# A change to a kernel

A Trainium2 kernel in raw Bass. Each change is traced through the code before it is run; then its result is given, and at the end why.

## The inputs

The reference program's inputs, by name, type and shape:

~~~text
x: float32 [12500, 256]
src: int32 [200000]
dst: int32 [200000]
edge_weight: float32 [200000]
L0_gnn_W: float32 [256, 256]
L0_gnn_b: float32 [256]
L0_gnn_W1: float32 [256, 256]
L0_gnn_b1: float32 [256]
L0_gnn_W2: float32 [256, 256]
L0_gnn_b2: float32 [256]
L0_mix_w_qkv: float32 [256, 768]
L0_mix_b_qkv: float32 [768]
L0_mix_kln_g: float32 [32]
L0_mix_kln_b: float32 [32]
L0_mix_vln_g: float32 [32]
L0_mix_vln_b: float32 [32]
L0_mix_w1: float32 [256, 256]
L0_mix_b1: float32 [256]
L0_mix_w2: float32 [256, 256]
L0_mix_b2: float32 [256]
L0_ffn_gamma: float32 [256]
L0_ffn_beta: float32 [256]
L0_ffn_Wr: float32 [256, 8]
L0_ffn_br: float32 [8]
L0_ffn_W1: float32 [8, 256, 512]
L0_ffn_b1: float32 [8, 512]
L0_ffn_W2: float32 [8, 512, 256]
L0_ffn_b2: float32 [8, 256]
~~~

## The kernel

This version passes the check below. Parts that the changes do not touch are left out, as marked.

~~~python
from contextlib import ExitStack
import concourse.bass as bass
from concourse import mybir
P = 128
N_NODES, D, N_EDGES = 12500, 256, 200000
HEADS, HEADC = 8, 32
N_EXPERTS, HIDDEN = 8, 512
EPS = 1e-5
DC = D // P
HC = HIDDEN // P
BLOCKS = -(-N_NODES // P)
assert BLOCKS % 2 == 0
# ... lines 13 to 15 left out
assert EDGE_COLS * P >= N_EDGES
STEP_TILES = 16
STEPS = 104
TILES = STEPS * STEP_TILES
TILES_USED = N_EDGES // P + BLOCKS
assert TILES >= TILES_USED
FIRST_PAIR = 56
assert all(STEP_TILES * min(FIRST_PAIR + i, STEPS) * BLOCKS >= 2 * (i + 1) * TILES_USED for i in range(PAIRS))
DST_BITS = 14
SPARE = 6
assert ((1 << DST_BITS) - NODES) % (SPARE * P) == 0 and NODES < 1 << DST_BITS and SPARE * D <= TILES
GRANULE_BITS = 3
GRANULE = 1 << GRANULE_BITS
LOT = 28
# ... lines 30 to 32 left out
assert LOT <= PLACE_ROW
LOW_BLOCKS, HIGH_BLOCKS, SIDE_BY_SIDE = 8, 16, 2
HIST_ROWS, HIST_COLS = SIDE_BY_SIDE * HIGH_BLOCKS, SIDE_BY_SIDE * LOW_BLOCKS
HIST_LOTS = 512 // HIST_COLS
HIST_BANKS = -(-(EDGE_COLS // LOT) // HIST_LOTS)
assert LOW_BLOCKS * HIGH_BLOCKS >= BLOCKS and LOT % SIDE_BY_SIDE == 0 and HIST_BANKS == 2
# ... lines 39 to 45 stand in the diff
NOWHERE = 1 << 17
RANK_COLS = 512 // BLOCKS
RANK_BANKS = -(-LOT // RANK_COLS)
assert LOTS * LOT == EDGE_COLS and LOTS % 4 == 0 and GROUPS_OUT * GRANULE * P < SAME and SLOTS_OUT % 2 == 0
assert PIECES * SLOTS_OUT <= 512 and RANK_BANKS <= 6 and TILES * P < GRANULE * NOWHERE // 2 and LOTS <= P // 2
assert NODES <= 1 << DST_BITS
BANKS_BY_ACT = 3
SIDES = 2
SIDE = LOT // SIDES
assert SIDE * SIDES == LOT
STAGES = 4
assert BLOCKS % 4 == 2 and BLOCKS // 4 + 1 < LOTS // 2 - 1 and STAGES == EARLY_CHUNK
RING = 4
BIAS_PIECES = 3
assert STEPS <= P and STEPS % 2 == 0 and STEPS >= BLOCKS and STEP_TILES % (2 * RING) == 0
# ... lines 61 to 65 left out
assert sum(PARTS) == BLOCKS
PART_FROM = (0, PARTS[0])
LOGIT_BLOCKS = -(-BLOCKS * N_EXPERTS // D)
assert PARTS[0] >= 2 * LOGIT_BLOCKS and LOGIT_BLOCKS % 2 == 0
# ... lines 70 to 88 left out
F32, I32, BF16 = mybir.dt.float32, mybir.dt.int32, mybir.dt.bfloat16
ALU = mybir.AluOpType
ACT = mybir.ActivationFunctionType
AX = mybir.AxisListType
# ... lines 93 to 97 left out
def gps_layer(nc, A, out):
    with ExitStack() as whole:
# ... lines 100 to 102 left out
        def sem(name):
            k.sems.append(nc.alloc_semaphore(name=name))
            return k.sems[-1]
# ... lines 106 to 109 left out
        k.sem, k.phase_done = sem, phase_done
        k.sb = lambda name, shape, dt=F32, ctx=whole: ctx.enter_context(nc.sbuf_tensor(name, shape, dt))
        k.ps = lambda name, shape, ctx: ctx.enter_context(nc.psum_tensor(name, shape, F32))
# ... lines 113 to 151 left out
            k.acc = k.sb("acc", [P, BLOCKS, D], F32, sums)
# ... lines 153 to 169 left out
            k.recs = k.sb("recs", [P, TILES + STEP_TILES, 2], I32, kv_consts)
# ... lines 171 to 194 left out
    s.pieces = lent(PIECES * EDGE_COLS // 2, BF16).rearrange("p (v n) -> p v n", v=PIECES)
    s.counts = lent(LOTS * BLOCKS // 2, BF16).rearrange("p (k b) -> p k b", b=BLOCKS)
    s.before = lent(LOT * P // 2, BF16).rearrange("p (c e) -> p c e", e=P)
# ... lines 198 to 212 left out
def same_block(dve, s, buf, lot):
    return dve.tensor_tensor(
        s.same[:, buf, :, :].rearrange("p c (b two) -> p c b two", two=2),
        s.iota_b[:, 0:BLOCKS].rearrange("p (b two) -> p b two", two=2).unsqueeze(1).to_broadcast([P, LOT, BLOCKS // 2, 2]),
        s.block2[:, bass.ds(lot * LOT, LOT), :].unsqueeze(2).to_broadcast([P, LOT, BLOCKS // 2, 2]), ALU.is_equal)
def setup(k, s):
    nc, A = k.nc, k.A
    with ExitStack() as ctx:
        sb = lambda name, shape, dt=F32: k.sb(name, shape, dt, ctx)
        lent = s.lent
        s.taken = s.scratch_from
# ... lines 224 to 230 stand in the diff
        gcn_b1 = sb("gcn_b1", [P, DC])
        wqkv = sb("wqkv", [P, DC, 3 * D])
        bqkv = sb("bqkv", [1, 3 * D])
# ... lines 234 to 301 left out
        src_in, dst_in, ew_in, small_in, big_in = (k.sem(n) for n in ("src_in", "dst_in", "ew_in", "small_in", "big_in"))
# ... lines 303 to 312 left out
        piece_cast = k.sem("piece_cast")
# ... lines 314 to 317 left out
        with nc.Block() as block:
            @block.sync
            def _(sp):
                sp.dma_start(src, A["src"]).then_inc(src_in, 16)
                sp.dma_start(dst, A["dst"]).then_inc(dst_in, 16)
                sp.dma_start(ew, A["ew"]).then_inc(ew_in, 16)
                for to, w in ((gcn_W, A["gnn_W"]), (gcn_W1, A["gnn_W1"]), (wqkv, A["w_qkv"]), (k.gcn_w2, A["gnn_W2"]),
                              (k.mix_w1, A["mix_w1"]), (k.mix_w2, A["mix_w2"])):
                    sp.dma_start(to[:, :, :], rows(w)).then_inc(big_in, 16)
# ... lines 327 to 338 left out
                with nc.allow_non_contiguous_dma(reason="rows of 98 words, two for each lot"):
# ... lines 340 to 344 left out
                sp.wait_ge(zeroed, 144 + 16 * len(range(NODES, 1 << DST_BITS, SPARE * P)))
            @block.scalar
            def _(act):
                with nc.allow_non_contiguous_dma(reason="columns of a few hundred words"):
                    for to, b in ((gcn_b, A["gnn_b"]), (gcn_b1, A["gnn_b1"]), (k.mix_b1, A["mix_b1"])):
                        act.dma_start(to[:, :], col(b)).then_inc(small_in, 16)
# ... lines 351 to 355 left out
                    for j, v in enumerate((A["vln_g"], A["vln_b"])):
                        for h in range(HEADS_PER_CHUNK):
                            act.dma_start(k.kv_gb[h * HEADC:(h + 1) * HEADC, j:j + 1],
                                          v.rearrange("(e o) -> e o", o=1)).then_inc(small_in, 16)
                    for c in range(DC):
                        for h in range(HEADS_PER_CHUNK):
# ... lines 362 to 373 stand in the diff
                    act.activation(hist[:, g * HIST_LOTS:g * HIST_LOTS + n, :].rearrange("p k b -> p (k b)"),
                                   ps_cnt[g][0:HIST_ROWS, 0:n * HIST_COLS], ACT.Copy).then_inc(cnt_copied, 1)
                for w, to in enumerate((gcn_WT, k.wqT)):
                    act.wait_ge(wT_ready, w + 1)
                    act.activation(to[:, :, :], psW[:, :, 0:D], ACT.Copy).then_inc(wT_copied, 1)
                act.wait_ge(folded, 1)
                act.activation(k.gcn_w[:, :, :], psO[:, :].rearrange("p (c n) -> p c n", c=DC),
                               ACT.Copy).then_inc(fold_copied, 1)
                act.wait_ge(turned_done, 1)
                act.activation(place_rows[:, :, :],
                               ps_cnt[3][0:LOTS, 0:2 * P].rearrange("p (j b) -> p j b", j=2)[:, :, 0:BLOCKS],
                               ACT.Copy).then_inc(rows_cast, 1)
# ... lines 386 to 417 left out
            def _(dve):
                pairs = lambda a: a.rearrange("p (n two) -> p n two", two=2)
                def two_lots_of(i):
                    h = i % 2
                    part = slice(2 * LOT * i, 2 * LOT * (i + 1))
                    start_after(dve, hist_done, i - 1)
                    for at, of, count, made in ((at_high, high2, HIGH_BLOCKS, pair_high), (at_low, low2, LOW_BLOCKS, pair_low)):
                        shape = [P, 2 * LOT, count // 2, 2]
                        dve.tensor_tensor(at[:, h, :, :].rearrange("p c (b two) -> p c b two", two=2),
                                          pairs(s.iota_b[:, 0:count]).unsqueeze(1).to_broadcast(shape),
                                          of[:, part, :].unsqueeze(2).to_broadcast(shape), ALU.is_equal).then_inc(made, 1)
# ... lines 429 to 437 left out
                def rows_before():
                    dve.wait_ge(const_cast, 7)
                    dve.tensor_scalar(is_block[:, :], row[:, :], float(BLOCKS - 2), None, ALU.is_lt).then_inc(const_cast, 1)
                    dve.tensor_scalar(far[:, :], row[:, :], float(PLACE_ROW) - 2.5, -float(P), ALU.is_gt, ALU.mult).then_inc(before_step, 1)
# ... lines 442 to 459 left out
                def centred_weights():
# ... lines 461 to 466 left out
                    for c in range(DC):
                        for t in range(2):
                            dve.tensor_reduce(kv_mean[:, c, t, :], view[:, c, 1 + t, :, :], AX.X, ALU.add).then_inc(centred, 1)
                    bview = bqkv[:, :].rearrange("p (h t e) -> p t h e", t=3, e=HEADC)
                    for t in range(2):
                        dve.tensor_reduce(b_mean[:, t, :], bview[:, 1 + t, :, :], AX.X, ALU.add).then_inc(centred, 1)
# ... lines 473 to 488 left out
                dve.tensor_scalar(block_i, src, 10, None, ALU.arith_shift_right).then_inc(split_done, 1)
                dve.tensor_scalar(tmp_i, src, 7, LOW_BLOCKS - 1, ALU.arith_shift_right, ALU.bitwise_and).then_inc(split_done, 1)
                dve.wait_ge(split_done, 2)
                dve.tensor_copy(high2, block_i.unsqueeze(2).to_broadcast([P, EDGE_COLS, 2])).then_inc(split_done, 1)
                dve.tensor_copy(low2, tmp_i.unsqueeze(2).to_broadcast([P, EDGE_COLS, 2])).then_inc(split_done, 1)
# ... lines 494 to 500 left out
                dve.tensor_scalar(block_i, src, 7, None, ALU.arith_shift_right).then_inc(split_done, 1)
                two_lots_of(2)
                dve.wait_ge(split_done, 5)
# ... lines 504 to 534 stand in the diff
                two_lots_of(22)
                rows_of_totals()
                for i in range(23, LOTS // 2):
# ... lines 538 to 545 left out
                dve.tensor_tensor(ahead[:, :], upto[:, :], total[:, :], ALU.subtract).then_inc(offs, 1)
                dve.tensor_scalar(edges_i[:, :], upto[:, LOTS - 1:LOTS], float(P - 1), None, ALU.add).then_inc(offs, 1)
# ... lines 548 to 551 left out
                dve.tensor_scalar(odd_i[:, :], ahead_i[:, :], GRANULE - 1, None, ALU.bitwise_and).then_inc(offs, 1)
# ... lines 553 to 565 left out
                dve.tensor_scalar(run3_i[:, :], run_i[:, :], float(GRANULE - 1), None, ALU.add).then_inc(offs, 1)
# ... lines 567 to 574 left out
                dve.tensor_scalar(start32[:, :], ps_cnt[1][:, 64:65], float(P // GRANULE), None, ALU.mult).then_inc(offs, 1)
                dve.tensor_copy(first_run[:, :], ps_cnt[1][:, 0:LOTS]).then_inc(offs, 1)
                dve.wait_ge(offs, 17)
                dve.tensor_tensor(where[:, :], quarter_i[:, :], first_run[:, :], ALU.subtract).then_inc(offs, 1)
# ... lines 579 to 585 left out
                dve.tensor_scalar(place_part_i[:, 0, :], place_i[:, :], -64, None, ALU.bitwise_and).then_inc(offs, 1)
                dve.tensor_scalar(place_part_i[:, 1, :], place_i[:, :], 63, None, ALU.bitwise_and).then_inc(offs, 1)
# ... lines 588 to 595 left out
                dve.tensor_tensor(diff_rest[:, :], half_diff[:, :], s.step_diff[:, :, 0], ALU.subtract).then_inc(offs, 1)
# ... lines 597 to 599 left out
                dve.tensor_tensor(diff_rest2[:, :], diff_rest[:, :], s.step_diff[:, :, 1], ALU.subtract).then_inc(offs, 1)
# ... lines 601 to 676 left out
def sort_edges(k, s):
# ... lines 678 to 680 left out
    with ctx:
# ... lines 682 to 693 left out
        high_i = sb("sort_high_i", [P, LOT], I32)
        low_i = sb("sort_low_i", [P, LOT], I32)
# ... lines 696 to 698 left out
        rec = sb("sort_rec", [P, 2, SLOTS_OUT, 2])
# ... lines 700 to 707 left out
        OUT = ps_out[:, 0:PIECES * SLOTS_OUT].rearrange("p (v s) -> p v s", v=PIECES)
# ... lines 709 to 718 left out
        BY_DVE = RANK_BANKS - BANKS_BY_ACT
        COLS_BY_ACT = RANK_COLS * BANKS_BY_ACT
        REDUCED_CREDIT, PICK_CREDIT, ONE, TWO, VALUED_CREDIT = BY_DVE, COLS_BY_ACT, 1, 2, 2 * SIDES
# ... lines 722 to 736 left out
        with nc.Block() as block:
            @block.sync
            def _(sp):
                for n in range(0, BLOCKS, STAGES):
                    count = min(STAGES, BLOCKS - n)
                    for u, at in enumerate(k.naturals(sp, n, count)):
                        start_after(sp, squared, n + u + 1 - STAGES)
                        sp.dma_start(k.x_early[:, u:u + 1, :], x_blocks[:, bass.ds(at, 1), :]).then_inc(staged[u], 16)
                    if 0 < n <= EARLY_CHUNK * (EARLY_CHUNKS - 1):
                        for u, at in enumerate(k.naturals(sp, n, EARLY_CHUNK)):
                            sp.dma_start(k.x_early[:, n + u:n + u + 1, :], x_blocks[:, bass.ds(at, 1), :]).then_inc(early_in, 16)
                for u, at in enumerate(k.naturals(sp, 0, EARLY_CHUNK)):
                    sp.wait_ge(squared, BLOCKS)
                    sp.dma_start(k.x_early[:, u:u + 1, :], x_blocks[:, bass.ds(at, 1), :]).then_inc(early_in, 16)
                sp.wait_ge(early_in, 16 * EARLY_CHUNK * EARLY_CHUNKS)
# ... lines 752 to 758 stand in the diff
                        pool.indirect_dma_start(
                            out=k.granules[h], out_offset=bass.IndirectOffsetOnAxis(addr[:, h, g:g + 1], 0),
                            in_=rec[:, h, g * GRANULE:(g + 1) * GRANULE, :].rearrange("p s w -> p (s w)"), in_offset=None,
# ... lines 762 to 766 left out
            def _(act):
                act.wait_ge(own_made, 1)
                def picks(n, h):
                    act.wait_ge(q_done, n + ONE)
# ... lines 771 to 778 left out
                def keep_counts(n, h):
                    act.wait_ge(counted, n + 1)
                    act.activation(s.counts[0:LOT, bass.ds(n, 1), :], COUNTED[h].unsqueeze(1), ACT.Copy).then_inc(cnt_kept, 1)
                keep_counts(0, 0)
                picks(0, 0)
                def moments(n, h, i):
# ... lines 785 to 789 left out
                    act.activation(of_two[:, 0, 0:2], sums[:, :], ACT.Copy, scale=-1.0 / D).then_inc(meaned, 1)
# ... lines 791 to 795 left out
                    act.activation(k.moments[:, bass.ds(n - 1, 1), :], of_two[:, :, :], ACT.Copy).then_inc(stored, 1)
                def body(n, h, i, left, with_x=False):
                    act.wait_ge(valued_done, SIDES * (n - 1) + VALUED_CREDIT)
                    for side in range(SIDES):
                        act.activation(piece2[:, h, side, :, :, :],
                                       s.pieces[:, :, bass.ds(n * LOT + side * SIDE, SIDE)].unsqueeze(3).to_broadcast(
                                           [P, PIECES, SIDE, 2]), ACT.Copy).then_inc(piece2_done, 1)
                    act.wait_ge(moved_done, n - 1 + TWO)
# ... lines 804 to 820 left out
            def _(dve):
                dve.memset(own[:, :], -SAME).then_inc(own_made, 1)
                dve.sem_inc(reduced, REDUCED_CREDIT)
# ... lines 824 to 830 stand in the diff
                        c = cols(g)
                        dve.wait_ge(ranked, BY_DVE * n + g - BANKS_BY_ACT + 1)
                        dve.tensor_reduce(q[:, c.start:c.stop],
                                          ps_rank[g][:, 0:BLOCKS * len(c)].rearrange("p (c b) -> p c b", b=BLOCKS),
                                          AX.X, ALU.max).then_inc(reduced, 1)
# ... lines 836 to 838 left out
                    dve.wait_ge(q_done, n + 1 + ONE)
                    dve.tensor_scalar(lane_i[:, :], q_i[:, :], GRANULE_BITS, P - 1, ALU.arith_shift_right,
                                      ALU.bitwise_and).then_inc(split_done, 1)
                    dve.tensor_scalar(high_i[:, :], q_i[:, :], 7, GROUP_MASK, ALU.arith_shift_right,
                                      ALU.bitwise_and).then_inc(split_done, 1)
                    dve.tensor_scalar(low_i[:, :], q_i[:, :], GRANULE - 1, None, ALU.bitwise_and).then_inc(split_done, 1)
                    dve.wait_ge(split_done, 3 * n + 3)
                    dve.tensor_tensor(slot_i[:, :], high_i[:, :], low_i[:, :], ALU.bitwise_or).then_inc(slot_done, 1)
# ... lines 847 to 849 left out
                def routes(n, h):
                    dve.wait_ge(lane2_done, n + 1)
                    dve.tensor_tensor(in_lane[:, h, :, :].rearrange("p c (l two) -> p c l two", two=2),
# ... lines 853 to 856 left out
                    dve.tensor_tensor(in_slot[:, :, :].rearrange("p c (s two) -> p c s two", two=2),
# ... lines 858 to 861 left out
                    for side in range(SIDES):
                        dve.wait_ge(piece2_done, SIDES * n + side + 1)
                        dve.tensor_tensor(
                            valued[:, h, side, :, :, :].rearrange("p v c (s two) -> p v c s two", two=2),
                            in_slot[:, side * SIDE:(side + 1) * SIDE, :].rearrange("p c (s two) -> p c s two", two=2).unsqueeze(
                                1).to_broadcast([P, PIECES, SIDE, SLOTS_OUT // 2, 2]),
                            piece2[:, h, side, :, :, :].unsqueeze(3).to_broadcast([P, PIECES, SIDE, SLOTS_OUT // 2, 2]),
                            ALU.mult).then_inc(valued_done, 1)
                def lift(n):
                    dve.wait_ge(moved_done, n + 1 + TWO)
                    dve.tensor_reduce(moved[:, :], MOVED, AX.X, ALU.add).then_inc(shifted, 1)
                def leave(n, h, i):
                    start_after(dve, scattered[h], SCATTERS * i)
# ... lines 875 to 881 stand in the diff
                positions(0)
                def body(n, h, i, left):
# ... lines 884 to 892 left out
            def _(pe):
                pe.sem_inc(moved_done, TWO)
                def count(n, h):
                    pe.wait_ge(same_done, n + 1)
                    start_after(pe, shifted, n - 1 + ONE)
# ... lines 898 to 918 left out
                def moves(n, h):
                    pe.wait_ge(passed_done, n + 1)
                    pe.wait_ge(shifted, n + ONE)
                    for g in range(GROUPS_OUT):
                        last = pe.matmul(MOVED[:, g, :], passed[:, h, g * P:(g + 1) * P],
                                         s.step_diff[:, bass.ds(n, 1), 0:3][:, 0, :], start=True, stop=True)
# ... lines 925 to 931 stand in the diff
                            pe.wait_ge(valued_done, SIDES * n + side + 1 + VALUED_CREDIT)
                        last = pe.matmul(OUT, in_lane[:, h, c, :], valued[:, h, side, :, at, :], start=(c == 0),
# ... lines 934 to 945 left out
def degrees_rows_table(k):
    nc, A = k.nc, k.A
    TRIPS = TILES // P
    GROUP = P // 2
# ... lines 950 to 956 left out
    HIGH, LOW = P // 32, 32
# ... lines 958 to 964 left out
    with ExitStack() as ctx:
        sb = lambda name, shape, dt=F32: k.sb(name, shape, dt, ctx)
        lent = k.acc[:, BLOCKS - 2 * TRIPS:, :].rearrange("p (r g) w -> p r g w", r=2)
        by_tile = [lent[:, r, :, :] for r in range(2)]
        rest = by_tile[0].rearrange("p g w -> p (g w)")[:, 0:TILES]
        rest2 = by_tile[0].rearrange("p g w -> p (g w)")[:, TILES:2 * TILES]
        numbers_from, bias_from = BLOCKS - 3 * TRIPS, BLOCKS - 3 * TRIPS - 11
        numbers = k.acc[:, numbers_from:numbers_from + TRIPS, :].rearrange("p g w -> p (g w)").bitcast(I32)
        high_i, low_i = numbers[:, 0:TILES], numbers[:, TILES:2 * TILES]
        bias_room = k.acc[0:1, bias_from:numbers_from, :].rearrange("p g w -> p (g w)")
        pieces = bias_room[:, 0:5 * D].bitcast(BF16)[:, 0:BIAS_PIECES * 3 * D].rearrange("p (v d) -> p v d", v=BIAS_PIECES)
# ... lines 976 to 983 left out
        last_ew3 = sb("rows_ew3", [P, TILES - FIRST, EW_PIECES, 2], BF16)
        iota_b = sb("rows_iota_b16", [P, LOW], BF16)
# ... lines 986 to 994 left out
        at_high = sb("rows_at_high", [P, GROUP, HIGH], BF16)
        at_low = sb("rows_at_low", [P, 2, GROUP, LOW], BF16)
        weighted = sb("rows_weighted", [P, 2, GROUP, EW_PIECES, HIGH], BF16)
        kept = sb("rows_kept", [LOW, 2, HIGH, P])
# ... lines 999 to 1004 left out
        row_shift = sb("rows_scaled_shift", [P, BLOCKS])
        ps_T = [k.ps(f"ps_rows_T{r}", [P, 512], ctx) for r in range(2)]
# ... lines 1007 to 1012 stand in the diff
        x_in = [k.sem(f"rows_x_in{c}") for c in range(EARLY_CHUNKS, NORMS)]
        table_out, bias_put, bias_cut = k.sem("rows_table_out"), k.sem("rows_bias_put"), k.sem("rows_bias_cut")
        (iota_made, const_done, joined, turned, unturned, loc_done, two_done, piece_done, rest_done, deg_begun,
         high_done, low_done, weighted_done, tile_summed, tile_kept, gathered, gathered_kept, block_summed, deg_added,
         guarded_done, root_done, inverse_done, dinv_done, act_scaled, dve_scaled, std_done, rstd_done,
         shift_done, up_done, begun_done, of_block_done, spread_done, scales_done) = (
            k.sem("rows_" + name) for name in ("iota_made const_done joined turned unturned loc_done two_done piece_done rest_done "
            "deg_begun high_done low_done weighted_done tile_summed tile_kept gathered gathered_kept block_summed deg_added "
            "guarded_done root_done inverse_done dinv_done act_scaled dve_scaled std_done rstd_done "
            "shift_done up_done begun_done of_block_done spread_done scales_done").split())
# ... lines 1023 to 1025 left out
        span = lambda g: range(g, min(g + 4, TRIPS))
        blocks_of = lambda c: range(NORM * c, min(NORM * c + NORM, BLOCKS))
        x = lambda n: k.x_early[:, n, :] if n < NORM * EARLY_CHUNKS else k.acc[:, n, :]
        parts = [(slice(0, FIRST), first_ew3), (slice(FIRST, TILES), last_ew3)]
        pairs = lambda a: a.rearrange("p (n two) -> p n two", two=2)
# ... lines 1031 to 1040 left out
        with nc.Block() as block:
            @block.sync
            def _(sp):
                for n, g in enumerate(range(0, TRIPS, 4)):
                    part = slice(g, span(g).stop)
                    for r in range(2):
                        sp.dma_start(by_tile[r][:, part, :],
                                     k.records[r].rearrange("(g p l) w -> p g (l w)", p=P, l=P)[:, part, :]).then_inc(recs_in[n], 16)
                def load(c):
# ... lines 1050 to 1052 left out
                    if b.stop > numbers_from:
                        sp.wait_ge(spread_done, 2)
                    if b.stop > BLOCKS - 2 * TRIPS:
                        sp.wait_ge(piece_done, 6)
# ... lines 1057 to 1069 left out
                sp.dma_start(k.bias3[:, :], pieces[0:1, :, :]).then_inc(bias_put, 16)
# ... lines 1071 to 1084 left out
            def _(pool):
# ... lines 1086 to 1088 left out
                def blocks_of_tiles(j):
# ... lines 1090 to 1094 left out
                    pool.tensor_tensor(of_block[:, j % 2, :], begun[:, 0:BLOCKS], begun[:, 1:], ALU.subtract).then_inc(of_block_done, 1)
# ... lines 1096 to 1098 left out
                pool.tensor_scalar(high_i, k.recs[:, 0:TILES, 1], 0.0, tile_col[:, 0:1], ALU.is_equal, ALU.mult).then_inc(spread_done, 1)
# ... lines 1100 to 1102 left out
            def _(act):
                act.activation(std[:, :].rearrange("p (k u) -> p k u", u=2), k.moments[:, :, 2:4], ACT.Sqrt, scale=1.0 / D,
                               bias=k.eps[:, :]).then_inc(std_done, 1)
                ew = k.recs[:, 0:TILES, 1].bitcast(F32)
                def piece(v, of):
                    for part, ew3 in parts:
                        act.activation(ew3[:, :, v, :], of[:, part].unsqueeze(2).to_broadcast([P, part.stop - part.start, 2]),
                                       ACT.Identity).then_inc(piece_done, 1)
# ... lines 1111 to 1117 stand in the diff
                act.wait_ge(rest_done, 2)
                piece(1, rest)
                act.wait_ge(rest_done, 4)
                piece(2, rest2)
# ... lines 1122 to 1135 left out
                def put_own(j):
                    at = k.naturals(act, own_share(j).start, len(own_share(j)))
                    act.wait_ge(act_scaled, act_total(j))
                    for u, n in enumerate(own_share(j)):
# ... lines 1140 to 1150 left out
            def _(dve):
                def cut_bias():
                    dve.memset(k.ones3[:, :], 1.0).then_inc(bias_cut, 1)
                    cut = 1
                    for left, part in ((k.bias_sum[0:1, :], slice(0, D)), (k.bkv[0:1, :], slice(D, 3 * D))):
                        for v in range(BIAS_PIECES):
                            dve.tensor_copy(pieces[:, v, part], left).then_inc(bias_cut, 1)
                            cut += 1
                            if v + 1 < BIAS_PIECES:
                                dve.wait_ge(bias_cut, cut)
                                dve.tensor_tensor(bias_rest[:, v, part], left, pieces[:, v, part], ALU.subtract).then_inc(bias_cut, 1)
# ... lines 1162 to 1171 left out
                assert 4 * len(recs_in) == STEP_TILES
                dve.memset(k.recs[:, TILES:, :], 0).then_inc(deg_begun, 1)
                dve.memset(deg[:, :], 1.0).then_inc(deg_begun, 1)
                dve.tensor_copy(iota_b[:, :], k.iota_row[:, 0:LOW]).then_inc(const_done, 1)
# ... lines 1176 to 1185 left out
                for n, g in enumerate(range(0, TRIPS, 4)):
                    part = slice(g, span(g).stop)
                    blocks_begun(range(4 * n, 4 * n + 4))
# ... lines 1189 to 1203 stand in the diff
                dve.tensor_copy(low2[:, :, :], low_i[:, :].unsqueeze(2).to_broadcast([P, TILES, 2])).then_inc(two_done, 1)
                ew = k.recs[:, 0:TILES, 1].bitcast(F32)
                def rests(v, of, to):
                    for m, (part, ew3) in enumerate(parts):
                        dve.wait_ge(piece_done, 2 * v + m + 1)
                        dve.tensor_tensor(to[:, part], of[:, part], ew3[:, :, v, 0], ALU.subtract).then_inc(rest_done, 1)
                rests(0, ew, rest)
                rests(1, rest, rest2)
                dve.wait_ge(two_done, 2)
                dve.wait_ge(piece_done, 6)
                def one_hots(g):
                    r = g % 2
                    part = slice(g * GROUP, (g + 1) * GROUP)
                    ew3 = first_ew3[:, part, :, :] if g < FIRST_GROUPS else last_ew3[:, part.start - FIRST:part.stop - FIRST, :, :]
                    start_after(dve, weighted_done, g)
                    dve.tensor_tensor(
                        at_high[:, :, :].rearrange("p t (a two) -> p t a two", two=2),
                        pairs(iota_b[:, 0:HIGH]).unsqueeze(1).to_broadcast([P, GROUP, HIGH // 2, 2]),
                        high2[:, part, :].unsqueeze(2).to_broadcast([P, GROUP, HIGH // 2, 2]), ALU.is_equal).then_inc(high_done, 1)
                    start_after(dve, tile_summed, g - 1)
                    dve.tensor_tensor(
                        at_low[:, r, :, :].rearrange("p t (c two) -> p t c two", two=2),
                        pairs(iota_b).unsqueeze(1).to_broadcast([P, GROUP, LOW // 2, 2]),
                        low2[:, part, :].unsqueeze(2).to_broadcast([P, GROUP, LOW // 2, 2]), ALU.is_equal).then_inc(low_done, 1)
# ... lines 1228 to 1234 left out
                def keep(g):
# ... lines 1236 to 1238 left out
                    for q in range(2):
                        at = g % 2 * GROUP + q * HALF_BANK
                        dve.tensor_reduce(kept[:, j % 2, :, at:at + HALF_BANK],
                                          ps_t[g % 2][q][0:LOW, 0:HALF_BANK * WIDE].rearrange(
                                              "c (t v a) -> c a t v", v=EW_PIECES, a=HIGH), AX.X, ALU.add).then_inc(tile_kept, 1)
# ... lines 1244 to 1268 left out
                                          ALU.add).then_inc(dve_scaled, 1)
                for g in range(GROUPS_T + 6):
                    if g < GROUPS_T:
# ... lines 1272 to 1278 stand in the diff
                        degrees((g - 4) // 2)
                    if g >= 5 and g % 2 == 1 and (g - 5) // 2 < TRIPS:
                        inverse_roots((g - 5) // 2)
                    if g >= 6 and g % 2 == 0 and (g - 6) // 2 < TRIPS:
                        scaled((g - 6) // 2)
# ... lines 1284 to 1290 stand in the diff
                                            by_tile[0][:, j, :].rearrange("p (l w) -> p w l", w=2)[:, w, :], k.ident[:, :])
                    last.then_inc(turned, 1)
                pe.wait_ge(unturned, len(turns))
                def gather(j):
                    pe.wait_ge(tile_kept, 4 * j + 4)
                    start_after(pe, gathered_kept, j)
                    for a in range(HIGH):
                        last = pe.matmul(ps_d[:, a * LOW:(a + 1) * LOW], kept[:, j % 2, a, :], k.ident[0:LOW, 0:LOW],
# ... lines 1299 to 1336 left out
def gather_and_mix(k):
# ... lines 1338 to 1348 left out
    with ExitStack() as ctx:
        sb = lambda name, shape, dt=F32: k.sb(name, shape, dt, ctx)
        idx = sb("idx", [P, 2, STEP_TILES], I32)
        loc_i = sb("loc_i", [P, 2, STEP_TILES], I32)
# ... lines 1353 to 1395 left out
        two = lambda bank: bank.rearrange("p (c n) -> p c n", c=2)
        ps_T, ps_h, ps_o, ps_f = two(ps_xT[:, :]), two(ps_kv[:, :]), two(ps_vk[:, :]), two(ps_ksum[:, :])
# ... lines 1398 to 1411 left out
        (idx_done, loci_done, loc_done, ewt_done, gather_held) = (
            k.sem(name) for name in "idx_done loci_done loc_done ewt_done gather_held".split())
# ... lines 1414 to 1456 left out
        with nc.Block() as block:
# ... lines 1458 to 1506 left out
            def _(pool):
# ... lines 1508 to 1512 left out
                def gather_step(n, h):
                    pool.wait_ge(idx_done, n + 1)
                    for t in range(STEP_TILES):
                        if t % 2 == 0:
                            start_after(pool, summed_up[t // 2], n)
                            pool.sem_inc(gather_held, 1)
# ... lines 1519 to 1527 left out
            def _(act):
                with nc.allow_non_contiguous_dma(reason="columns of a few hundred words"):
                    for to, b in ((k.gb[:, 0, :], A["gamma"]), (k.gb[:, 1, :], A["beta"])):
                        act.dma_start(to, b.rearrange("(c p) -> p c", p=P)).then_inc(consts_in, 16)
# ... lines 1532 to 1537 left out
                def skips(i, u, uses):
                    act.wait_ge(in_skip[u], 32 * uses)
                    act.sem_inc(head_held, 1)
# ... lines 1541 to 1554 left out
                def aggregated(n, i):
                    act.wait_ge(added[ALL_TILES], n)
                    start_after(act, h7T_done, i)
                    act.sem_inc(head_held, 1)
# ... lines 1559 to 1566 left out
                def transposed(i):
                    act.wait_ge(h7T_done, i + 1)
                    start_after(act, gcn_hid, i)
                    act.activation(h7T, ps_T, ACT.Copy).then_inc(h7T_copied, 1)
# ... lines 1571 to 1624 left out
            def _(dve):
                dve.memset(eps2[:, :], EPS * EPS).then_inc(eps2_made, 1)
                dve.memset(zeros[:, :], 0.0).then_inc(kv_consts, 1)
                dve.memset(kv[:, :, :, P:], 1.0).then_inc(kv_consts, 1)
                def unpack(h, n):
# ... lines 1630 to 1637 stand in the diff
                def make_pick(h, t):
                    made = dve.tensor_scalar(pick[:, h, t, :], k.iota_row[:, :], loc[:, h, t:t + 1], ewt[:, h, t:t + 1],
                                             ALU.is_equal, ALU.mult)
# ... lines 1641 to 1647 left out
                def squares(m):
                    dve.wait_ge(k_sq, m + 1)
                    start_after(dve, k_sd, m)
                    dve.tensor_reduce(ss[:, :], sq[:, :].rearrange("p (g e) -> p g e", e=HEADC), AX.X,
# ... lines 1652 to 1669 left out
                def from_sums():
# ... lines 1671 to 1673 left out
                    dve.tensor_scalar(hbn[:, :], hb, float(N_NODES), None, ALU.mult).then_inc(kv_step, 1)
# ... lines 1675 to 1701 left out
                def skipped(i, u, uses):
                    dve.wait_ge(all_out, i + 1)
                    dve.wait_ge(skip_made, 2 * i + 2)
                    dve.sem_inc(head_held, 1)
                    dve.tensor_tensor(k.acc[:, bass.ds(2 * i, 2), :], ps_o, skip[:, u, :, :], ALU.add).then_inc(x1_done, 1)
                def moments(i):
                    dve.wait_ge(x1_done, i + 1)
                    dve.sem_inc(head_held, 1)
                    for h in both:
                        dve.bn_stats(stats[:, h, :], k.acc[:, bass.ds(2 * i + h, 1), :][:, 0, :]).then_inc(stats_done, 1)
                def variances(i):
                    dve.wait_ge(stats_done, 2 * i + 2)
                    dve.sem_inc(head_held, 1)
# ... lines 1715 to 1719 left out
                def normalised(i):
# ... lines 1721 to 1723 left out
                    dve.sem_inc(head_held, 1)
                    for h in both:
                        dve.tensor_scalar(xl[:, h:h + 1, :], k.acc[:, bass.ds(2 * i + h, 1), :], mv[:, h, 0:1],
                                          rstd[:, h:h + 1], ALU.subtract, ALU.mult).then_inc(xl_done, 1)
                def scores(i):
                    dve.wait_ge(lg_done, i + 1)
                    dve.wait_ge(x1_out, 16 * LOGIT_BLOCKS // 2)
                    dve.sem_inc(head_held, 1)
# ... lines 1732 to 1735 left out
                dve.wait_ge(loc_done, 1)
# ... lines 1737 to 1749 left out
                def step(n, h, mode, base, q, turn):
# ... lines 1751 to 1757 left out
                    dve.wait_ge(loc_done, n + 2)
# ... lines 1759 to 1787 left out
            def _(pe):
# ... lines 1789 to 1870 left out
                def turn_sums(i):
                    pe.wait_ge(h7_done, 2 * i + 2)
                    start_after(pe, h7T_copied, i)
                    turn_pair(ps_T, h7).then_inc(h7T_done, 1)
# ... lines 1875 to 1934 left out
def route(k):
    nc = k.nc
    with ExitStack() as ctx:
# ... lines 1938 to 2018 left out
        with nc.Block() as block:
# ... lines 2020 to 2029 left out
            def _(act):
# ... lines 2031 to 2033 left out
                for n, (f, at, j, c) in enumerate(CHUNKS_P):
# ... lines 2035 to 2037 left out
                    act.activation(coded[:, m, :, :], at_lane[:, m, :, :], ACT.Copy, scale=code[:, j, c:c + 1]).then_inc(coded_done, 1)
# ... lines 2039 to 2059 left out
            def _(dve):
# ... lines 2061 to 2077 left out
                dve.tensor_tensor(gap[:, :], best[:, 1, :], best[:, 0, :], ALU.subtract).then_inc(gap_done, 1)
# ... lines 2079 to 2122 left out
                dve.tensor_scalar(lane_i, pos, P - 1, None, ALU.bitwise_and).then_inc(routed, 1)
                dve.tensor_scalar(tile_i[:, :], pos, 7, None, ALU.logical_shift_right).then_inc(routed, 1)
# ... lines 2125 to 2154 left out
                dve.tensor_scalar(gather_id, word, 16 - 7, (P - 1) * ROW_STEP, ALU.logical_shift_right, ALU.bitwise_and).then_inc(ids_step, 1)
                dve.tensor_scalar(of_block, word, 23, ROW_STEP - 1, ALU.logical_shift_right, ALU.bitwise_and).then_inc(ids_step, 1)
                dve.tensor_scalar(of_choice, word, 31 - SLOT_BITS, SLOT_ROWS, ALU.logical_shift_right,
                                  ALU.bitwise_and).then_inc(ids_step, 1)
                dve.tensor_scalar(unused, joint, 0.0, float(SKIPPED), ALU.is_equal, ALU.mult).then_inc(ids_step, 1)
# ... lines 2160 to 2191 left out
def experts(k):
    nc, A = k.nc, k.A
    with ExitStack() as ctx:
# ... lines 2195 to 2262 left out
        with nc.Block() as block:
# ... lines 2264 to 2299 left out
            def _(pool):
                def gather(t, u):
                    pool.wait_ge(idx_done, t + 1)
                    pool.sem_inc(held, 1)
                    pool.indirect_dma_start(out=xrow[:, u, :], out_offset=None, in_=k.ffn_rows,
                                            in_offset=bass.IndirectOffsetOnAxis(idx[:, u, 0:1], 0)).then_inc(got[u], 16)
                def body(t, u, i):
# ... lines 2307 to 2310 left out
                    pool.sem_inc(held, 1)
# ... lines 2312 to 2465 left out
~~~

## The check

Each version is built for the chip and then run in the instruction-level simulator with its race detector on. The run must end, and the outputs must be finite and agree with the reference within bounds. A version can fail by a data race, a semaphore race, a deadlock, NaN or inf, wrong values, a read of memory that it has not written, or a refusal by the build. The simulator fills memory that was never written with NaN and refuses most reads of bytes that still belong to an earlier tile.

## Change 1, to the kernel above

~~~diff
--- before.py
+++ after.py
@@ -39,7 +39,10 @@
 EARLY_CHUNK, EARLY_CHUNKS = 4, 5
 GROUPS_OUT = -(-(LOT * P + BLOCKS * 2 * (GRANULE - 1)) // (GRANULE * P))
 SLOTS_OUT = GROUPS_OUT * GRANULE
-PIECES = 6
+PIECES = 4
+ROW_AT = 16
+ROUND_BITS = 7
+assert DST_BITS <= 14 and BLOCKS < P - 1 and P == 128
 SAME = 8192.0
 GROUP_MASK = 7 << GRANULE_BITS
 assert GROUPS_OUT <= 8
@@ -224,7 +227,8 @@
         src, dst, block_i, tmp_i = (lent(EDGE_COLS, I32) for _ in range(4))
         ew = lent(EDGE_COLS)
         zero = lent(TILES)
-        rest, rest2 = src.bitcast(F32), block_i.bitcast(F32)
+        short_ew, rest = tmp_i.bitcast(F32), block_i.bitcast(F32)
+        ew_bits = ew.bitcast(I32)
         gcn_W = sb("gcn_W", [P, DC, D])
         gcn_W1 = sb("gcn_W1", [P, DC, D])
         gcn_b = sb("gcn_b", [P, DC])
@@ -362,12 +366,15 @@
                             act.dma_start(k.bq[h * HEADC:(h + 1) * HEADC, c:c + 1],
                                           heads_q[c * HEADS_PER_CHUNK + h, 0:1, :].rearrange("o e -> e o")
                                           ).then_inc(small_in, 16)
-                for v, of in enumerate((tmp_i, block_i, tmp_i, ew, rest, rest2)):
-                    if v == 3:
-                        act.wait_ge(ew_in, 16)
-                    else:
-                        act.wait_ge(piece_done, v + 1 if v < 3 else v)
-                    act.activation(s.pieces[:, v, :], of, ACT.Copy).then_inc(piece_cast, 1)
+                low_half = lambda words: words.bitcast(BF16).rearrange("p (n two) -> p n two", two=2)[:, :, 0]
+                act.wait_ge(piece_done, 1)
+                act.activation(s.pieces[:, 0, :], low_half(tmp_i), ACT.Copy).then_inc(piece_cast, 1)
+                act.wait_ge(piece_done, 4)
+                act.activation(s.pieces[:, 1, :], low_half(src), ACT.Copy).then_inc(piece_cast, 1)
+                act.wait_ge(piece_done, 5)
+                act.activation(s.pieces[:, 2, :], short_ew, ACT.Copy).then_inc(piece_cast, 1)
+                act.wait_ge(piece_done, 6)
+                act.activation(s.pieces[:, 3, :], rest, ACT.Copy).then_inc(piece_cast, 1)
                 act.wait_ge(hist_done, LOTS // 2)
                 for g in range(HIST_BANKS):
                     n = min(HIST_LOTS, LOTS - g * HIST_LOTS)
@@ -504,31 +511,35 @@
                 dve.tensor_copy(s.block2, block_i.unsqueeze(2).to_broadcast([P, EDGE_COLS, 2])).then_inc(split_done, 1)
                 two_lots_of(3)
                 two_lots_of(4)
-                dve.tensor_scalar(tmp_i, src, P - 1, 14, ALU.bitwise_and, ALU.logical_shift_left).then_inc(piece_done, 1)
                 two_lots_of(5)
                 two_lots_of(6)
                 dve.wait_ge(dst_in, 16)
-                dve.tensor_scalar(block_i, dst, (P - 1) << 7, None, ALU.bitwise_and).then_inc(piece_done, 1)
+                dve.tensor_scalar(tmp_i, dst, 1 << DST_BITS, None, ALU.bitwise_or).then_inc(piece_done, 1)
                 two_lots_of(7)
                 two_lots_of(8)
-                dve.wait_ge(piece_cast, 1)
-                dve.tensor_scalar(tmp_i, dst, P - 1, None, ALU.bitwise_and).then_inc(piece_done, 1)
+                dve.wait_ge(ew_in, 16)
+                dve.tensor_scalar(block_i, ew_bits, (1 << ROUND_BITS) - 1, 64, ALU.bitwise_and, ALU.bitwise_xor).then_inc(piece_done, 1)
+                dve.wait_ge(piece_done, 1)
+                dve.tensor_scalar(dst, src, P - 1, 64 << 7, ALU.bitwise_and, ALU.bitwise_or).then_inc(piece_done, 1)
                 two_lots_of(9)
                 two_lots_of(10)
                 two_lots_of(11)
+                dve.wait_ge(piece_done, 3)
+                dve.scalar_tensor_tensor(out=src, in0=block_i, scalar=float(P), in1=dst, op0=ALU.mult,
+                                         op1=ALU.add).then_inc(piece_done, 1)
                 numbers()
                 two_lots_of(12)
                 two_lots_of(13)
                 rows_before()
                 two_lots_of(14)
                 two_lots_of(15)
-                dve.wait_ge(piece_cast, 4)
-                dve.tensor_tensor(rest, ew, s.pieces[:, 3, :], ALU.subtract).then_inc(piece_done, 1)
+                dve.wait_ge(piece_cast, 1)
+                dve.tensor_scalar(tmp_i, ew_bits, -(1 << ROUND_BITS), None, ALU.bitwise_and).then_inc(piece_done, 1)
                 two_lots_of(16)
                 two_lots_of(17)
                 two_lots_of(18)
-                dve.wait_ge(piece_cast, 5)
-                dve.tensor_tensor(rest2, rest, s.pieces[:, 4, :], ALU.subtract).then_inc(piece_done, 1)
+                dve.wait_ge(piece_cast, 3)
+                dve.tensor_tensor(rest, short_ew, s.pieces[:, 2, :], ALU.subtract).then_inc(piece_done, 1)
                 two_lots_of(19)
                 two_lots_of(20)
                 two_lots_of(21)
@@ -752,7 +763,7 @@
             @block.gpsimd
             def _(pool):
                 def body(n, h, i, left):
-                    pool.wait_ge(rec_done, n + 1 + ONE)
+                    pool.wait_ge(rec_done, 2 * (n + 1) + TWO)
                     pool.wait_ge(addr_done, n + 1)
                     pool.sem_inc(held, 1)
                     for g in range(GROUPS_OUT):
@@ -824,7 +835,7 @@
                 dve.sem_inc(picked, PICK_CREDIT)
                 dve.sem_inc(q_done, ONE)
                 dve.sem_inc(valued_done, VALUED_CREDIT)
-                dve.sem_inc(rec_done, ONE)
+                dve.sem_inc(rec_done, TWO)
                 dve.sem_inc(shifted, ONE)
                 def positions(n):
                     for g in range(BANKS_BY_ACT, RANK_BANKS):
@@ -875,7 +886,9 @@
                     dve.wait_ge(shifted, n + 1 + ONE)
                     dve.tensor_tensor(addr[:, h, :], moved[:, :], s.granule_col, ALU.add).then_inc(addr_done, 1)
                     dve.wait_ge(out_done, n + 1)
-                    dve.tensor_reduce(rec[:, h, :, :], OUT.rearrange("p (w j) s -> p s w j", w=2), AX.X,
+                    dve.tensor_copy(rec[:, h, :, :].bitcast(BF16)[:, :, 0:2],
+                                    OUT[:, 0:2, :].rearrange("p j s -> p s j")).then_inc(rec_done, 1)
+                    dve.tensor_reduce(rec[:, h, :, 1], OUT[:, 2:, :].rearrange("p j s -> p s j"), AX.X,
                                       ALU.add).then_inc(rec_done, 1)
                 for h in range(2):
                     same_block(dve, s, h, h).then_inc(same_done, 1)
@@ -925,7 +938,7 @@
                     last.then_inc(moved_done, 1)
                 def compact(n, h):
                     pe.wait_ge(lane_done, n + 1)
-                    pe.wait_ge(rec_done, n + ONE)
+                    pe.wait_ge(rec_done, 2 * n + TWO)
                     for c in range(LOT):
                         side, at = c // SIDE, c % SIDE
                         if at == 0:
@@ -1007,6 +1020,7 @@
         ps_t = [[k.ps(f"ps_rows_tile{r}{q}", [P, 512], ctx) for q in range(2)] for r in range(2)]
         ps_d = k.ps("ps_rows_degT", [P, 512], ctx)
         DEG = [ps_T[r][:, 0:BLOCKS] for r in range(2)]
+        low_bits_done, whole = k.sem("rows_low_bits_done"), k.sem("rows_whole")
         step_made, places_ready, tiles_begun = k.sem("step_made"), k.sem("places_ready"), k.sem("tiles_begun")
         places_out, places_in = k.sem("places_out"), k.sem("places_in")
         recs_in = [k.sem(f"rows_recs_in{g}") for g in range(len(range(0, TRIPS, 4)))]
@@ -1111,7 +1125,7 @@
                 for n, (w, g) in enumerate(turns):
                     act.wait_ge(turned, n + 1)
                     to = k.recs[:, g * P:span(g).stop * P, w]
-                    act.activation(to if w == 0 else to.bitcast(F32), ps_T[n % 2][:, 0:P * len(span(g))],
+                    act.activation(to.bitcast(F32), ps_T[n % 2][:, 0:P * len(span(g))],
                                    ACT.Identity).then_inc(unturned, 1)
                 act.wait_ge(unturned, len(turns))
                 piece(0, ew)
@@ -1189,15 +1203,22 @@
                     dve.wait_ge(recs_in[n], 32)
                     dve.tensor_tensor(by_tile[0][:, part, :], by_tile[0][:, part, :], by_tile[1][:, part, :],
                                       ALU.add).then_inc(joined, 1)
+                    words = by_tile[0][:, part, :].bitcast(I32).rearrange("p g (l w) -> p g l w", w=2)
+                    low_bits = by_tile[1][:, part, 0:P].bitcast(I32)
+                    dve.wait_ge(joined, n + 1)
+                    dve.tensor_scalar(low_bits, words[:, :, :, 0], ROW_AT + 7, (1 << ROUND_BITS) - 1, ALU.logical_shift_right,
+                                      ALU.bitwise_and).then_inc(low_bits_done, 1)
+                    dve.wait_ge(low_bits_done, n + 1)
+                    dve.tensor_tensor(words[:, :, :, 1], words[:, :, :, 1], low_bits, ALU.bitwise_or).then_inc(whole, 1)
                 dve.wait_ge(tiles_begun, STEP_TILES)
                 dve.tensor_scalar(places_i[:, :], tiles_in[:, :], float(D), -float(D), ALU.mult, ALU.add).then_inc(places_ready, 1)
                 for n, (w, g) in enumerate(turns):
                     part = slice(g * P, span(g).stop * P)
                     if w == 0:
                         dve.wait_ge(unturned, n + 1)
-                        dve.tensor_scalar(high_i[:, part], k.recs[:, part, 0], DST_BITS + 5, None,
-                                          ALU.logical_shift_right).then_inc(loc_done, 1)
-                        dve.tensor_scalar(low_i[:, part], k.recs[:, part, 0], DST_BITS, LOW - 1, ALU.logical_shift_right,
+                        dve.tensor_scalar(high_i[:, part], k.recs[:, part, 0], ROW_AT + 5, HIGH - 1, ALU.logical_shift_right,
+                                          ALU.bitwise_and).then_inc(loc_done, 1)
+                        dve.tensor_scalar(low_i[:, part], k.recs[:, part, 0], ROW_AT, LOW - 1, ALU.logical_shift_right,
                                           ALU.bitwise_and).then_inc(loc_done, 1)
                 dve.wait_ge(loc_done, len(turns))
                 dve.tensor_copy(high2[:, :, :], high_i[:, :].unsqueeze(2).to_broadcast([P, TILES, 2])).then_inc(two_done, 1)
@@ -1272,7 +1293,7 @@
                         one_hots(g)
                     if g == 1:
                         dve.wait_ge(spread_done, 1)
-                        dve.tensor_tensor(k.recs[:, 0:TILES, 0], k.recs[:, 0:TILES, 0], high_i, ALU.max).then_inc(spread_done, 1)
+                        dve.tensor_tensor(k.recs[:, 0:TILES, 0], k.recs[:, 0:TILES, 0], high_i, ALU.bitwise_or).then_inc(spread_done, 1)
                     if 1 <= g <= GROUPS_T:
                         keep(g - 1)
                     if g >= 4 and g % 2 == 0 and (g - 4) // 2 < TRIPS:
@@ -1284,7 +1305,7 @@
             @block.tensor
             def _(pe):
                 for n, (w, g) in enumerate(turns):
-                    pe.wait_ge(joined, g // 4 + 1)
+                    pe.wait_ge(joined if w == 0 else whole, g // 4 + 1)
                     start_after(pe, unturned, n - 1)
                     for j in span(g):
                         last = pe.transpose(ps_T[n % 2][:, (j - g) * P:(j - g + 1) * P],
@@ -1630,8 +1651,8 @@
                     now = k.recs[:, bass.ds(n * STEP_TILES, STEP_TILES), :]
                     dve.tensor_scalar(idx[:, h, :], now[:, :, 0], (1 << DST_BITS) - 1, None,
                                       ALU.bitwise_and).then_inc(idx_done, 1)
-                    dve.tensor_scalar(loc_i[:, h, :], now[:, :, 0], DST_BITS, None,
-                                      ALU.logical_shift_right).then_inc(loci_done, 1)
+                    dve.tensor_scalar(loc_i[:, h, :], now[:, :, 0], ROW_AT, P - 1, ALU.logical_shift_right,
+                                      ALU.bitwise_and).then_inc(loci_done, 1)
                     dve.tensor_copy(ewt[:, h, :].bitcast(I32), now[:, :, 1]).then_inc(ewt_done, 1)
                     dve.wait_ge(loci_done, n + 1)
                     dve.tensor_copy(loc[:, h, :], loc_i[:, h, :]).then_inc(loc_done, 1)
~~~

### Trace

1. The hunks, in order.
   - Constants: `PIECES` 6 to 4; new `ROW_AT = 16`, `ROUND_BITS = 7`, one assert.
   - Setup aliases: `short_ew` over `tmp_i`, `rest` over `block_i`, `ew_bits` over `ew`; `rest2` is gone.
   - Setup, ACT: four casts into `s.pieces`, waiting on `piece_done` 1, 4, 5, 6.
   - Setup, DVE: six `piece_done` increments; writes `tmp_i`, `block_i`, `dst`, `src`, `tmp_i`, `rest`.
   - Sort: `rec_done` counts two per lot (pool wait, credit, PE wait); `rec` is filled by a bf16 copy and a reduce.
   - Rows: semaphores `low_bits_done` and `whole`; ACT copies both words as F32; DVE ORs the low weight bits; shifts use `ROW_AT`; max becomes `bitwise_or`; PE waits on `whole` for word 1.
   - Gather: `loc_i` is shifted by 16 and masked.

2. Encoding of piece 0. `tmp_i = dst | 1<<14`, and its low half is read as bf16. For dst 0 this is 0x4000; for 12499 (0x30D3) it is 0x70D3. Could it be inf or NaN, which would poison every one-hot product? Inf begins at 0x7F80, meaning dst 16256 = 127*128. `assert BLOCKS < P - 1` keeps blocks 0 to 97 below that. Pad values come from the input, whose making is not printed. For real nodes every value is finite and normal.

3. Encoding of piece 1. `block_i = (ew_bits & 127) ^ 64`, `dst = (src & 127) | 8192`, `src = block_i*128 + dst`. The largest value is 16256+8192+127 = 24575, below 2^24, so the fp32 ALU is exact. With low bits 0: 64*128+8192 = 0x4000. With 63: 127*128+8192 = 0x5F80. With 64: 0x2000. With 127: 63*128+8192 = 0x3F80. The exponent field runs from 64 to 191: never zero, never 255, sign clear. The field above bit 7 is low+128 or low, so masking with 127 returns the low bits. The row sits in bits 0 to 6.

4. Weight precision. `short_ew` clears 7 of the 24 significant bits and leaves 17. Its bf16 rounding keeps 8, and the remainder is at most 256 units, which bf16 holds exactly. Two pieces therefore reproduce `short_ew`, whose low seven bits are zero, and a later OR restores `ew` bit for bit.

5. Setup ordering. `piece_done` goes 1 `tmp_i`, 2 `block_i`, 3 `dst`, 4 `src`, 5 `tmp_i`, 6 `rest`.
   - Is `dst` overwritten while update 1 reads it? `dve.wait_ge(piece_done, 1)` closes that.
   - `src` is written after `wait_ge(piece_done, 3)`, so `block_i` and `dst` have landed and the read of `src` by update 3 is over. The older `src >> 7` read lies behind `wait_ge(split_done, 5)`.
   - `tmp_i` is rewritten after `piece_cast` 1, when ACT has read it.
   - `rest` over `block_i` comes after `piece_cast` 3. That implies `piece_done` 5, hence the `scalar_tensor_tensor` is over and `short_ew` has landed.
   - ACT waits 1, 4, 5, 6 against DVE waits on casts 1 and 3: cast 3 needs only update 5, which precedes the wait for it. There is no cycle.
   - `ew` is read after the new `wait_ge(ew_in, 16)`.
   - `numbers()` now runs after `src` is changed; its body is left out, so whether it reads `src` cannot be tested.

6. Does `block_i` at update 2 overwrite what the `s.block2` copy still reads? Both are on DVE, with lots 3 to 8 between them, and the Trainium skill's VectorE page describes a pipeline flush after each op, with stale reads as the unsafe case. This is a write after a read in that strict FIFO, and several ops intervene. It holds.

7. Sort counts. The credit is 2. `leave(n)` adds 2. Pool waits 2(n+1)+2: n=0 gives 4, reached after both writes; n=55 gives 114, the final total. PE `compact(n)` waits 2n+2: 2 at n=0 (the credit), 4 at n=1 once both readers of `OUT` for lot 0 are over, 112 at n=55. The counts agree.

8. Shapes. GROUPS_OUT = ceil((3584+1372)/1024) = 5, SLOTS_OUT 40; `OUT` has 160 columns, within 512. `rec[:, h]` is [P,40,2] F32, bitcast to [P,40,4]; `0:2` is both halves of word 0. `OUT[:, 0:2]` as "p s j" is [P,40,2]. The reduce takes [P,40,2] to [P,40]. The bf16 write goes to SBUF, so the narrow-PSUM-write rule is not met. Each slot is one piece plus zeros, so fp32 to bf16 is exact. An empty slot gives word 0.

9. Word 0 then passes through fp32: joining two tables, transposing, and ACT Identity. Could arithmetic flush or round it? As fp32, a real record's exponent is the high half's, 64 to 191, always normal, and the other operand is zero. x+0 and x*1 keep all bits. ACT computes in fp32, and both sides are now F32, so no integer conversion intervenes.

10. Rows, n=0 to 3 (TRIPS 13, groups at 0, 4, 8, 12). `low_bits` uses `by_tile[1][:, part, 0:P]`, shape [P,4,128], and [P,1,128] at the last. Its join read is over through `wait_ge(joined, n + 1)`; the OR waits `low_bits_done` n+1. PE for w=1 waits `whole` g//4+1, 4 at the last. Does PE reading word 0 race with the OR? The OR writes only the odd words; PE's w=0 reads only the even ones, so the bytes are disjoint. Later `x` loads into that region wait on `piece_done` 6, which follows all turns and so `whole`.

11. Decode. `high_i` = >>21 & 3 (HIGH is 4), `low_i` = >>16 & 31, `loc_i` = >>16 & 127; idx masks 14 bits, dropping bit 14. Bit 31 is clear. The zeroed tail decodes to 0.

12. The spread: `high_i` is zero for a nonzero weight, so the OR leaves real records alone; max over fp32 would have rounded them. An empty record gets `tile_col` in both forms. A real edge with weight 0 may get another index below 2^14, times weight 0. The low table rows up to `1 << DST_BITS` are zeroed, by the `zeroed` count. Harmless.

13. Hidden places: `EW_PIECES` must stay 3, since `piece(2, rest2)` is kept; two more semaphores are allocated. Nothing printed contradicts them.

14. Weighing: the riskiest new access is the packed word read as a float through the join and the transpose; the `64 << 7` of piece 1 closes it by keeping it normal. The `src` overwrite is closed by `wait_ge(piece_done, 3)`. No printed line leads to a failure, so the forecast is that the version passes, with the remaining risk in the omitted lines.

Verdict before the run: it passes the check (chance of passing: 82 in 100).

### Result

The version passed the check. It also gave the right result on a Trainium2 chip.

## Why change 1 passed

A near version failed with a data race:

~~~text
RaceCondition: Single-core race (core 0)
WRITE(acc) without proper synchronization with prior op READ(acc) which is DVE instruction #25, but this WRITE is only synchronized with DVE instructions through #24.
Prior Instruction I-195 : DVE TensorScalarPtr wait:S[dst_in]>=16 out=[dt.int32@acc_set+17657:[[25088, 128], [1, 1568]]] in=[dt.int32@acc_set+14521:[[25088, 128], [1, 1568]], 16384] op0=AluOpType.bitwise_or reverse0=False op1=AluOpType.bypass reverse1=False apply_transpose=False is_tensor_scalar_addr=False is_scalar_tensor_tensor=False is_tensor_tensor_scan=False negate_second_output=False  update:S[piece_done]++1
[cut]
~~~

From that version to this one:

~~~diff
--- before.py
+++ after.py
@@ -520,4 +520,5 @@
                 dve.wait_ge(ew_in, 16)
                 dve.tensor_scalar(block_i, ew_bits, (1 << ROUND_BITS) - 1, 64, ALU.bitwise_and, ALU.bitwise_xor).then_inc(piece_done, 1)
+                dve.wait_ge(piece_done, 1)
                 dve.tensor_scalar(dst, src, P - 1, 64 << 7, ALU.bitwise_and, ALU.bitwise_or).then_inc(piece_done, 1)
                 two_lots_of(9)
~~~

The place most easily broken is `dst`, now reused as an output. Update 1 reads it: `dve.tensor_scalar(tmp_i, dst, 1 << DST_BITS, ...)`. Update 3 overwrites it: `dve.tensor_scalar(dst, src, P - 1, 64 << 7, ...)`. Between them stand `two_lots_of(7)`, `two_lots_of(8)` and update 2, all on the same engine.

The near version differs only by lacking `dve.wait_ge(piece_done, 1)`. Its message names that read: I-195, a `bitwise_or` with 16384, waiting on `dst_in`, is DVE instruction #25, while the write is synchronized only through #24. The likely reading is that `start_after(dve, hist_done, i - 1)` in `two_lots_of(8)` reaches back to the one-hots of `two_lots_of(6)`, which directly precede update 1. The definition of `start_after` is left out.

The message bears out the rule for two compute instructions on DVE: a write after a read needs a completion wait or an explicit drain, and issue order with intervening instructions does not count. `piece_done` reaches 1 only when update 1 completes, so the added wait supplies it.

The packed words also hold. Piece 1 ranges from 0x2000 to 24575, so its exponent field stays within 64 to 191. `rec_done` rises by two per lot, matching its changed waits. The passing version gave the right result on a chip; the near version's chip behaviour is not run.

The trace in hindsight. The forecast was right. Step 5 decided it with "`dve.wait_ge(piece_done, 1)` closes that".

Step 6 is false in its reason: "a write after a read in that strict FIFO, and several ops intervene. It holds." The near version also had intervening ops, two `two_lots_of` calls and update 2, and was refused. The `block2` read is likely covered by the `hist_done` wait in `two_lots_of(8)`, which reaches past that copy.

Recounts agree: 40 slots, 56 lots, final `rec_done` 114, 13 trips. Step 9's bit preservation through join, transpose and Identity was partly a guess; the correct outputs support it for this test's data. Steps 2, 5 and 13 rested on left-out lines: the padding, `numbers()` and `EW_PIECES`. The pass shows no fault there. Step 12 misnames the zeroed rows as low: the printed `zeroed` count ranges from `NODES` up to `1 << DST_BITS`, the rows above the nodes. What keeps a real edge of weight 0 harmless is the product with 0.

To carry over. When an edit turns a buffer that an earlier compute instruction on the same engine reads into an output, find the wait or the explicit drain that covers that read's completion; this race detector does not accept intervening compute instructions in its place.
